# A change to a kernel

A Trainium2 kernel in Tile for eight cores. Each change is traced through the code before it is run; then its result is given, and at the end why.

## The inputs

From the reference program:

~~~python
kernel_name = 'mk_metaformer_d1_conv_nhwc512_r4_652646'
~~~

The reference program's inputs, by name, type and shape, before any split over the cores:

~~~text
x: bfloat16 [1, 32, 128, 128]
L0_conv_z2: bfloat16 [1, 32, 128, 128]
L0_conv_z3: bfloat16 [1, 32, 128, 128]
L0_conv_ln1_w: bfloat16 [32]
L0_conv_ln1_b: bfloat16 [32]
L0_conv_ln2_w: bfloat16 [32]
L0_conv_ln2_b: bfloat16 [32]
L0_conv_ln3_w: bfloat16 [32]
L0_conv_ln3_b: bfloat16 [32]
L0_conv_ln5_w: bfloat16 [32]
L0_conv_ln5_b: bfloat16 [32]
L0_conv_l1_w: bfloat16 [32, 32]
L0_conv_l1_b: bfloat16 [32]
L0_conv_l2_w: bfloat16 [32, 32]
L0_conv_l2_b: bfloat16 [32]
L0_conv_l3_w: bfloat16 [32, 32]
L0_conv_l3_b: bfloat16 [32]
L0_conv_l4_w: bfloat16 [32, 32]
L0_conv_l4_b: bfloat16 [32]
L0_conv_l5_w: bfloat16 [32, 32]
L0_conv_l5_b: bfloat16 [32]
L0_conv_g1_w: bfloat16 [32, 32]
L0_conv_g1_b: bfloat16 [32]
L0_conv_g2_w: bfloat16 [32, 32]
L0_conv_g2_b: bfloat16 [32]
L0_conv_g3_w: bfloat16 [32, 32]
L0_conv_g3_b: bfloat16 [32]
L0_conv_g4_w: bfloat16 [32, 32]
L0_conv_g4_b: bfloat16 [32]
L0_conv_g5_w: bfloat16 [32, 32]
L0_conv_g5_b: bfloat16 [32]
L0_ffn_W_g: bfloat16 [128, 8]
L0_ffn_w1: bfloat16 [8, 128, 512]
L0_ffn_b1: bfloat16 [8, 512]
L0_ffn_w2: bfloat16 [8, 512, 128]
L0_ffn_b2: bfloat16 [8, 128]
~~~

## The kernel

This version passes the check below.

~~~python
import itertools
from concourse import mybir
A = mybir.ActivationFunctionType
PARITY = sum((bin(x).count("1") & 1) << (31 - x) for x in range(32))
I32 = mybir.dt.int32
OP = mybir.AluOpType
BF = mybir.dt.bfloat16
F32 = mybir.dt.float32
AX = mybir.AxisListType
G8 = [list(range(8))]
ROWS = ("core_a", "core_b", "hbm")
PROJ = ["l3", "g3", "l4", "g4", "l1", "g1", "l2", "g2", "g5"]
NORM = [("ln2", 0, 2), ("ln3", 2, 4), ("ln1", 4, 9)]
def input_shard_spec():
    s = (None, None, ROWS, None)
    return {"x": s, "L0_conv_z2": s, "L0_conv_z3": s}
def kernel(tc, ins, outs):
    nc = tc.nc
    V, S, T, P = nc.vector, nc.scalar, nc.tensor, nc.gpsimd
    ins = {k: v[:] for k, v in ins.items()}
    C = {k[len("L0_conv_"):]: v for k, v in ins.items() if k.startswith("L0_conv_")}
    out = outs[0][:]
    def f2(ap):
        return ap.rearrange("p a b -> p (a b)")
    with tc.sbuf_pool(name="sb", bufs=1) as sb, tc.manual_schedule():
        def tl(name, shape, dt=BF):
            return sb.tile(shape, dt, name=name)
        raw = {k: tl("raw_" + k, [128, 4, 128]) for k in ("x", "z2", "z3")}
        wr_ = tl("wraw", [33, 9, 32])
        lnw = tl("lnw", [32, 3])
        lnb = tl("lnb", [32, 3])
        gb = tl("gb", [128, 1])
        w5r = tl("w5r", [128, 4, 32])
        ln5w = tl("ln5w", [128, 4])
        w5 = tl("w5", [32, 32])
        ln5b = tl("ln5b", [32, 1])
        wg = tl("wg", [128, 8])
        b2 = tl("b2", [16, 128])
        b2d = tl("b2d", [16, 2, 128])
        w1r = tl("w1r", [128, 8, 512])
        w1 = tl("w1", [128, 8, 512])
        w2 = tl("w2", [128, 8, 4, 128])
        XT = [2, 1, 1]
        xs = [tl("xs%d" % k, [128, 8, 16, XT[k], 4]) for k in range(3)]
        xr = [tl("xr%d" % k, [128, 8, 16, XT[k], 4]) for k in range(3)]
        zs = tl("zs", [128, 4, 128])
        zr = tl("zr", [128, 4, 128])
        ob = [tl("ob%d" % g, [128, 128]) for g in range(4)]
        full = [tl("full%d" % k, [128, 8, 2, 128]) for k in range(2)]
        S.preload_act_table_set("natural_log_exp_and_others")
        def load(k, src):
            nc.sync.dma_start(out=f2(raw[k][:]), in_=src.rearrange("o c (a g) j -> a (o c) (g j)", a=4))
        def loadw(m):
            nc.sync.dma_start(out=wr_[0:32, m, :], in_=C[PROJ[m] + "_w"])
        def loadb(m, eng=P):
            eng.dma_start(out=wr_[32:33, m, :], in_=C[PROJ[m] + "_b"].unsqueeze(0))
        load("x", ins["x"])
        load("z2", C["z2"])
        load("z3", C["z3"])
        for m in (1, 0):
            loadw(m)
            loadb(m, nc.sync)
        for m in (3, 2):
            loadw(m)
            loadb(m, nc.sync)
        for m in (5, 4, 7, 6):
            loadw(m)
        loadb(7, nc.sync)
        loadw(8)
        loadb(8, nc.sync)
        w1v = ins["L0_ffn_w1"].rearrange("e h f -> h e f")
        nc.sync.dma_start(out=w1r[:, 0:2], in_=w1v[:, 0:2])
        nc.sync.dma_start(out=w1[127:128], in_=ins["L0_ffn_b1"].unsqueeze(0))
        nc.sync.dma_start(out=w1r[:, 2:4], in_=w1v[:, 2:4])
        nc.sync.dma_start(out=w5[:], in_=C["l5_w"])
        nc.sync.dma_start(out=ln5b[:], in_=C["ln5_b"].unsqueeze(1))
        nc.sync.dma_start(out=w1r[:, 4:8], in_=w1v[:, 4:8])
        nc.sync.dma_start(out=wg[:], in_=ins["L0_ffn_W_g"])
        nc.sync.dma_start(out=b2[:], in_=ins["L0_ffn_b2"].unsqueeze(0).broadcast_to([2, 8, 128]))
        pi = tl("pi", [128, 32], I32)
        ci = tl("ci", [128, 32], I32)
        qi = tl("qi", [128, 16], I32)
        par = tl("par", [128, 32], I32)
        P.iota(pi[:], pattern=[[0, 32]], base=0, channel_multiplier=1)
        P.iota(ci[:], pattern=[[1, 32]], base=0, channel_multiplier=0)
        P.iota(par[:], pattern=[[0, 32]], base=PARITY, channel_multiplier=0)
        P.iota(qi[:], pattern=[[-8, 16]], base=0, channel_multiplier=1)
        cw = tl("cw", [33, 3, 4, 32])
        for q, n in enumerate(["ln2", "ln3", "ln1"]):
            P.dma_start(out=lnw[:, q:q + 1], in_=C[n + "_w"].unsqueeze(1))
        for q, n in enumerate(["ln2", "ln3", "ln1"]):
            P.dma_start(out=lnb[:, q:q + 1], in_=C[n + "_b"].unsqueeze(1))
        ones = tl("ones", [128, 128])
        V.memset(ones[:], 1.0)
        junk = tl("junk", [128, 512])
        V.memset(junk[:], 0.0)
        uni = tl("uni", [128, 4, 32])
        V.memset(uni[:], 0.0)
        V.memset(uni[:, :, 0:1], 1.0 / 128)
        p1 = pi[:, 0:1]
        hv = tl("hv", [128, 32], I32)
        pm_ = tl("pm_", [128, 4], I32)
        V.tensor_tensor(hv[:], pi[:], ci[:], OP.bitwise_and)
        V.tensor_scalar(pm_[:, 0:1], p1, 5, None, OP.logical_shift_right)
        V.tensor_tensor(hv[:], par[:], hv[:], OP.logical_shift_left)
        bd4 = tl("bd4", [128, 4])
        V.tensor_tensor(bd4[:], ci[:, 0:4], pm_[:, 0:1].broadcast_to([128, 4]), OP.is_equal)
        V.tensor_scalar(hv[:], hv[:], -2147483648, 0x3F800000, OP.bitwise_and, OP.bitwise_or)
        had = hv[:].bitcast(F32)
        bd1 = tl("bd1", [128, 4, 32])
        V.tensor_copy(bd1[:], bd4[:].unsqueeze(2).broadcast_to([128, 4, 32]))
        hbd = tl("hbd", [128, 4, 32])
        V.tensor_mul(hbd[:], had.unsqueeze(1).broadcast_to([128, 4, 32]), bd1[:])
        V.memset(hbd[:, :, 0:1], 0.0)
        e0 = tl("e0", [128, 2, 16])
        V.tensor_scalar(e0[:, 0], qi[:], 0.0, None, OP.is_equal)
        V.tensor_scalar(e0[:, 1], qi[:], 7.0, None, OP.is_equal)
        ev = tl("ev", [128, 1], F32)
        no0 = tl("no0", [128, 1], F32)
        b4 = tl("b4", [128, 4, 8])
        hs = tl("hs", [32, 32])
        eps = tl("eps", [128, 2], F32)
        V.memset(eps[:, 0:1], 1e-5)
        V.memset(eps[:, 1:2], 1e-6)
        e5, e6 = eps[:, 0:1], eps[:, 1:2]
        selt = tl("selt", [128, 4, 128])
        seltv = selt[:].rearrange("p g (a c) -> p (g a) c", c=32)
        S.mul(cw[32:33], uni[32:33].unsqueeze(1).broadcast_to([1, 3, 4, 32]), 128.0)
        S.copy(seltv, e0[:, 0].unsqueeze(2).broadcast_to([128, 16, 32]))
        S.copy(seltv[:, :, 0], e0[:, 1])
        mi = tl("mi", [128, 16], F32)
        mip = tl("mip", [128, 4, 4])
        mi32 = tl("mi32", [128, 8, 16])
        m128 = mi32[:].rearrange("p r i -> p (r i)")
        bd = tl("bd", [128, 9, 4, 32])
        t1 = tl("t1", [128, 512])
        loadb(5)
        ident = tl("ident", [128, 128])
        xm1 = tl("xm1", [128, 512], F32)
        sel5 = tl("sel5", [16, 4, 4, 32])
        cp = tl("cp", [128, 1], F32)
        k5 = tl("k5", [128, 4, 16, 32])
        wgc = tl("wgc", [128, 8])
        g5 = tl("g5", [128, 512], F32)
        cg = tl("cg", [128, 512], F32)
        x1 = tl("x1", [128, 4, 128], F32)
        tn = tl("tn", [128, 4, 128])
        st = tl("st2", [128, 4, 6], F32)
        mv = tl("mv2", [128, 4, 2], F32)
        rx = tl("rx2", [128, 4], F32)
        def f4(ap):
            return ap.rearrange("p r i t c -> p r (i t c)")
        def f3(ap):
            return ap.rearrange("p r g j -> p r (g j)")
        cc_ = tc.collective(replica_groups=G8, sems=8,
                            shared_outs=[f4(xr[0][:]), f4(xr[1][:]), f4(xr[2][:]), f2(zr[:]), f3(full[0][:]), f3(full[1][:])])
        with cc_ as cc:
          with tc.psum_pool(name="ps1", bufs=1) as ps, tc.sbuf_pool(name="wk", bufs=1) as wk:
            def bank(name, b=None):
                if b is None:
                    return ps.tile([128, 512], F32, name=name, tag="t%d" % next(rot), bufs=1)
                return ps.tile([128, 512], F32, name=name, tag="t%d" % b, bufs=1)
            rot = itertools.cycle(range(7))
            pj = ps.tile([128, 512], F32, name="pj", tag="j", bufs=1)
            def warm(k, n=512):
                for q in range(k):
                    T.matmul(pj[:, 0:n], ones[:], junk[:, 0:n], start=True, stop=True)
            warm(2)
            dd = [bank("d%d" % k, k) for k in (1, 2, 3)]
            def unit(k):
                for q in range(k):
                    T.matmul(dd[q][:], f2(uni[:]), ones[:].unsqueeze(1).broadcast_to([128, 4, 128]), start=True, stop=False)
            def centre(src, n, b, k=1):
                d = dd[b - 1]
                for g in range(k):
                    w = 512 // k
                    T.matmul(d[:, w * g:w * g + w], f2(hbd[:]), f2(src[:])[:, w * g:w * g + w], start=False, stop=(g == k - 1))
                dt = wk.tile([128, 4, 128], BF, name="dt_" + n)
                S.copy(f2(dt[:]), d[:])
                if n == "z3":
                    sq = wk.tile([128, 4, 128], BF, name="sq_" + n)
                    S.activation(f2(sq[:]), d[:], A.Square)
                    return dt, sq
                return dt
            def square(dt, n):
                sq = wk.tile([128, 4, 128], BF, name="sq_" + n)
                V.tensor_mul(f2(sq[:]), f2(dt[:]), f2(dt[:]))
                return sq
            def var(sqs, n, b):
                k = len(sqs)
                v = bank("v_" + n, b)
                for q, sq in enumerate(sqs):
                    for g in range(4):
                        T.matmul(v[32 * g:32 * g + 32, 128 * q:128 * q + 128], f2(b4[:]), sq[:, g, :], start=(q == 0),
                                 stop=(q == k - 1), tile_position=(0, 32 * g))
                ln = wk.tile([128, k, 128], F32, name="ln_" + n)
                S.activation(f2(ln[:]), v[:, 0:128 * k], A.Ln, bias=ev[:])
                rs = wk.tile([128, k, 128], BF, name="rs_" + n)
                S.activation(f2(rs[:]), f2(ln[:]), A.Exp, scale=-0.5)
                return rs
            def select(rs, n, b):
                r = bank("r_" + n, b)
                for g in range(4):
                    T.matmul(r[:, 128 * g:128 * g + 128], selt[:, g, :], rs[:], start=(g == 0), stop=(g == 3))
                return r
            def scale(d, r, n):
                a = wk.tile([128, 4, 128], BF, name="a_" + n)
                V.tensor_mul(f2(a[:]), f2(d[:]), r[:])
                return a
            def foldmm(a, b, k):
                pw = bank("pw%d" % a, k)
                pwv = pw[:, 0:32 * (b - a)].rearrange("p (m c) -> p m c", c=32)
                todo = [(q, max(a, lo), min(b, hi)) for q, (n, lo, hi) in enumerate(NORM) if max(a, lo) < min(b, hi)]
                for q, l, h in todo:
                    T.matmul(pwv[:, l - a:h - a], f2(cw[:, q]), wr_[:, l:h, :], start=(l == a), stop=(h == b))
                return pwv
            def fold(a, b, pwv, eng=V):
                eng.tensor_mul(bd[:, a:b], pwv.unsqueeze(2).broadcast_to([128, b - a, 4, 32]),
                             bd1[:].unsqueeze(1).broadcast_to([128, b - a, 4, 32]))
            xt = raw["x"]
            st0 = wk.tile([128, 4, 6], F32, name="st")
            mv0 = wk.tile([128, 4, 2], F32, name="mv")
            for g in range(4):
                V.bn_stats(st0[:, g, :], xt[:, g, :])
            for g in range(4):
                V.bn_aggr(mv0[:, g, :], st0[:, g, :])
            V.tensor_scalar(hs[:], hbd[0:32, 0], 1.0 / 32, None, OP.mult)
            V.tensor_scalar(pm_[:, 1:2], p1, 31, None, OP.bitwise_and)
            V.tensor_scalar(pm_[:, 2:3], p1, 7, None, OP.bitwise_and)
            V.tensor_scalar(no0[:], pm_[:, 1:2], 0.0, 1.0 / 1024, OP.not_equal, OP.mult)
            V.tensor_scalar(ev[:], pm_[:, 2:3], 7.0, 1e-5, OP.is_equal, OP.max)
            V.tensor_scalar(b4[:], bd1[:, :, 0:8], no0[:], None, OP.mult)
            V.memset(b4[:, :, 7:8], 0.0)
            P.tensor_mul(cw[0:32], hs[:].unsqueeze(1).unsqueeze(1).broadcast_to([32, 3, 4, 32]),
                         lnw[:].unsqueeze(2).unsqueeze(3).broadcast_to([32, 3, 4, 32]))
            P.tensor_copy(cw[0:32, :, :, 0], lnb[:].unsqueeze(2).broadcast_to([32, 3, 4]))
            loadb(4)
            loadb(6)
            P.dma_start(out=w5r[:], in_=C["l5_w"].rearrange("(r a) d -> r a d", a=4).unsqueeze(1).broadcast_to([8, 16, 4, 32]))
            P.dma_start(out=ln5w[:], in_=C["ln5_w"].rearrange("(r a) -> r a", a=4).unsqueeze(1).broadcast_to([8, 16, 4]))
            P.dma_start(out=gb[:], in_=C["l5_b"].unsqueeze(0).unsqueeze(2).broadcast_to([4, 32, 1]))
            P.affine_select(out=ident[:], in_=ones[:], pattern=[[-1, 128]], compare_op=OP.is_equal,
                            fill=0.0, base=0, channel_multiplier=1)
            drop = tl("drop", [128, 128])
            P.affine_select(out=drop[:], in_=ident[:], pattern=[[0, 128]], compare_op=OP.not_equal,
                            fill=-1.0, base=-127, channel_multiplier=1)
            P.memset(drop[:, 127:128], 0.0)
            lx0 = wk.tile([128, 4], F32, name="lx")
            S.activation(lx0[:], mv0[:, :, 1], A.Ln, bias=e6)
            rx0 = wk.tile([128, 4], F32, name="rx")
            S.activation(rx0[:], lx0[:], A.Exp, scale=-0.5)
            unit(3)
            d2 = centre(raw["z2"], "z2", 1)
            d3, s3 = centre(raw["z3"], "z3", 2)
            warm(2)
            xn = wk.tile([128, 4, 128], BF, name="xn")
            for g in range(4):
                V.tensor_scalar(xn[:, g, :], xt[:, g, :], mv0[:, g, 0:1], rx0[:, g:g + 1], OP.subtract, OP.mult)
            s2 = square(d2, "z2")
            dx = centre(xn, "x", 3, 4)
            warm(2)
            rs = var([s2, s3], "z", 4)
            V.tensor_scalar(pm_[:, 3:4], p1, 15, None, OP.bitwise_and)
            V.tensor_tensor(mi[:], ci[:, 0:16], pm_[:, 3:4].broadcast_to([128, 16]), OP.is_equal)
            V.tensor_copy(mip[:], mi[:].rearrange("p (a g) -> p g a", g=4))
            sx = square(dx, "x")
            pwa = foldmm(0, 2, 6)
            fold(0, 2, pwa)
            warm(2)
            rsx = var([sx], "x", 5)
            pwc = foldmm(2, 4, 3)
            fold(2, 4, pwc)
            a2 = scale(d2, select(rs[:, 0], "z2", 0), "z2")
            r_3 = select(rs[:, 1], "z3", 1)
            r_x = select(rsx[:, 0], "x", 2)
            S.preload_act_table_set("exp_and_others")
            def main(a, m, b):
                dst = bank("pr%d" % m, b)
                for g in range(4):
                    o = dst[:].rearrange("p (s i g c) -> p g i s c", s=8, i=4, g=4)[:, g]
                    T.matmul(o, a[:, g, :], bd[:, m].rearrange("p i c -> p (i c)"), start=(g == 0), stop=(g == 3))
                return dst
            def gate(dst, lin, g, name):
                th = wk.tile([128, 512], F32, name="th_" + name)
                S.activation(th[:], g[:], A.Tanh, scale=0.5)
                V.scalar_tensor_tensor(dst.rearrange("p s i c -> p (s i) c"), th[:].rearrange("p (x c) -> p x c", c=4), 1.0,
                                       lin[:].rearrange("p (x c) -> p x c", c=4), OP.add, OP.mult)
            def send(k):
                inc = cc.remote_dma_broadcast_einops(f4(xr[k][:]), f4(xs[k][:]), remote_sem=cc.sems[k],
                                                     rearrange="R p S f -> S p R f")
                cc.wait_inc(cc.sems[k], inc, acquire=[f4(xr[k][:])])
            bk = {}
            pwb = foldmm(4, 6, 6)
            fold(4, 6, pwb)
            warm(1)
            bk[1] = main(a2, 1, 3)
            bk[0] = main(a2, 0, 4)
            ax = scale(dx, r_x, "x")
            a3 = scale(d3, r_3, "z3")
            pwd = foldmm(6, 8, 5)
            bk[5] = main(ax, 5, 6)
            bk[4] = main(ax, 4, 2)
            gate(xs[0][:, :, :, 0, :], bk[0], bk[1], "p2")
            pws = wk.tile([128, 2, 32], BF, name="pws")
            S.copy(pws[:], pwd)
            fold(6, 8, pws[:], P)
            pwe = foldmm(8, 9, 5)
            gate(xs[1][:, :, :, 0, :], bk[4], bk[5], "z12")
            pwt = wk.tile([128, 1, 32], BF, name="pwt")
            S.copy(pwt[:], pwe)
            fold(8, 9, pwt[:], P)
            P.tensor_mul(w5r[:], w5r[:], ln5w[:].unsqueeze(2).broadcast_to([128, 4, 32]))
            wc = tl("wc", [32, 4, 32])
            P.tensor_copy(wc[:], w5[:].unsqueeze(1).broadcast_to([32, 4, 32]))
            P.tensor_scalar(mi32[:], mi[:].unsqueeze(1).broadcast_to([128, 8, 16]), 1.0 / 32, None, OP.mult)
            send(1)
            bk[3] = main(a3, 3, 0)
            bk[2] = main(a3, 2, 1)
            gate(xs[0][:, :, :, 1, :], bk[2], bk[3], "p3")
            send(0)
            bk[7] = main(ax, 7, 3)
            bk[6] = main(ax, 6, 4)
            def k5slab(eng, a):
                eng.tensor_mul(k5[:, a], w5r[:, a].unsqueeze(1).broadcast_to([128, 16, 32]),
                               mip[:].rearrange("p g a -> p (g a)").unsqueeze(2).broadcast_to([128, 16, 32]))
            gate(xs[2][:, :, :, 0, :], bk[6], bk[7], "z13")
            send(2)
            pg = bank("pg", 6)
            T.matmul(pg[:], bd[:, 8].rearrange("p i c -> p (i c)"), f2(ax[:]), start=True, stop=True)
            S.activation(g5[:], pg[:], A.Tanh, scale=0.5)
            S.preload_act_table_set("natural_log_exp_and_others")
            pq = bank("pq")
            for a in range(4):
                T.matmul(pq[:, 0:32], m128, w5r[:, a, :], start=(a == 0), stop=(a == 3))
            V.tensor_sub(w5r[:], w5r[:], pq[:, 0:32].unsqueeze(1).broadcast_to([128, 4, 32]))
            P.tensor_scalar(sel5[:].rearrange("p g a c -> p (g a) c"),
                            mip[0:16].rearrange("p g a -> p (g a)").unsqueeze(2).broadcast_to([16, 16, 32]), 0.5, None, OP.mult)
            k5slab(P, 0)
            k5slab(P, 1)
            def prep(e, eng=S):
                pf = bank("pf")
                T.matmul(pf[:], drop[:], w1r[:, e, :], start=True, stop=True)
                if eng is V:
                    V.tensor_copy(w1[0:127, e], pf[0:127])
                else:
                    S.copy(w1[0:127, e], pf[0:127])
            def zc(t, k, c):
                return t[:, :, :, k, c].rearrange("p r i -> p (r i)")
            zt = wk.tile([128, 4, 128], BF, name="zt")
            for h in range(2):
                ptr = bank("ptr")
                for c in range(2):
                    T.matmul(ptr[:, 128 * c:128 * c + 128], zc(xr[1], 0, 2 * h + c), ident[:], start=(c == 0), stop=(c == 1))
                (V.tensor_copy, S.copy)[h](f2(zt[:, 2 * h:2 * h + 2]), ptr[:, 0:256])
            pk = bank("pk")
            T.matmul(pk[:, 0:1], f2(wc[:]), ln5b[:], start=True, stop=True)
            V.tensor_scalar(cp[:], pk[:, 0:1], gb[:], 0.5, OP.add, OP.mult)
            prep(0)
            pz = [bank("pz%d" % h) for h in range(2)]
            for h in range(2):
                for c in range(2):
                    T.matmul(pz[h][:, 128 * c:128 * c + 128], zc(xr[0], 0, 2 * h + c), zt[:, 2 * h + c, :],
                             start=(c == 0), stop=False)
            for h in range(2):
                for c in range(2):
                    T.matmul(pz[h][:, 128 * c:128 * c + 128], zc(xr[2], 0, 2 * h + c), zc(xr[0], 1, 2 * h + c),
                             start=False, stop=(c == 1))
            V.tensor_scalar(f2(zs[:, 0:2]), pz[0][:, 0:256], 0.25, None, OP.mult)
            S.activation(f2(zs[:, 2:4]), pz[1][:, 0:256], A.Copy, scale=0.25)
            prep(1)
            prep(2)
            prep(3)
            prep(4)
            inc = cc.remote_dma_broadcast_einops(f2(zr[:]), f2(zs[:]), remote_sem=cc.sems[3],
                                                 rearrange="R (S a) f -> S (R a) f")
            m8 = tl("m8", [16, 2], F32)
            P.affine_select(out=m8[:], in_=ones[0:16, 0:2], pattern=[[-8, 2]], compare_op=OP.is_ge, fill=0.0, base=0,
                            channel_multiplier=1)
            P.affine_select(out=m8[:], in_=m8[:], pattern=[[8, 2]], compare_op=OP.is_ge, fill=0.0, base=7,
                            channel_multiplier=-1)
            P.memset(t1[:], 1.0)
            P.tensor_mul(b2d[:], b2[:].unsqueeze(1).broadcast_to([16, 2, 128]), m8[:].unsqueeze(2).broadcast_to([16, 2, 128]))
            P.memset(w2[0:1, 0, 0, 0:1], 0.0)
            P.memset(w2[0:1, 4, 0, 0:1], 0.0)
            w2v = ins["L0_ffn_w2"].rearrange("e (p c) h -> p e c h", c=4)
            nc.sync.dma_start(out=w2[:, 0:4], in_=w2v[:, 0:4])
            nc.sync.dma_start(out=w2[:, 4:8], in_=w2v[:, 4:8])
            P.tensor_scalar(xm1[:], f2(raw["x"][:]), -1.0, None, OP.add)
            cc.wait_inc(cc.sems[3], inc, acquire=[f2(zr[:])])
            k5slab(V, 2)
            k5slab(V, 3)
            warm(2)
            pm = bank("pm")
            for c in range(4):
                T.matmul(pm[:, 0:128], m128, zr[:, c, :], start=(c == 0), stop=(c == 3))
            p5 = bank("p5")
            for g in range(4):
                for c in range(4):
                    T.matmul(p5[:, 128 * g:128 * g + 128], k5[:, c, 4 * g:4 * g + 4, :].rearrange("p i c -> p (i c)"),
                             zr[:, c, :], start=(c == 0 and g == 0), stop=(c == 3 and g == 3))
            d5 = wk.tile([128, 4, 128], BF, name="d5")
            sq5 = wk.tile([128, 4, 128], BF, name="sq5")
            for h in range(2):
                V.tensor_sub(d5[:, 2 * h:2 * h + 2], zr[:, 2 * h:2 * h + 2], pm[:, 0:128].unsqueeze(1).broadcast_to([128, 2, 128]))
                if h == 0:
                    S.activation(sq5[:, 0:2], d5[:, 0:2], A.Square)
                else:
                    V.tensor_mul(sq5[:, 2:4], d5[:, 2:4], d5[:, 2:4])
            pv = bank("pv")
            for c in range(4):
                T.matmul(pv[:, 0:128], m128, sq5[:, c, :], start=(c == 0), stop=(c == 3))
            qq = wk.tile([128, 512], F32, name="qq")
            V.scalar_tensor_tensor(qq[:], g5[:], 1.0, p5[:], OP.add, OP.mult)
            V.tensor_scalar(cg[:], g5[:], 1.0, cp[:], OP.add, OP.mult)
            l5 = wk.tile([128, 128], F32, name="l5")
            S.activation(l5[0:16], pv[0:16, 0:128], A.Ln, bias=eps[0:16, 0:1])
            r5 = wk.tile([16, 128], BF, name="r5")
            S.activation(r5[:], l5[0:16], A.Exp, scale=-0.5)
            prep(5)
            prep(6)
            pr = [bank("pr%d" % k) for k in range(2)]
            for g in range(4):
                T.matmul(pr[g > 0][:, 128 * g:128 * g + 128], sel5[:, g].rearrange("p a c -> p (a c)"), r5[:],
                         start=(g < 2), stop=(g in (0, 3)))
            zz = tl("zz", [128, 512], F32)
            ez = tl("ez", [128, 512], F32)
            u = tl("u", [128, 512], F32)
            H = [slice(0, 128), slice(128, 256), slice(256, 512)]
            h0, h1, h2 = H
            lx = wk.tile([128, 1], F32, name="lx2")
            x1f = f2(x1[:])
            def u_(h):
                V.scalar_tensor_tensor(u[:, h], zz[:, h], 0.0, xm1[:, h], OP.max, OP.add)
            def x1_(h):
                V.scalar_tensor_tensor(x1f[:, h], ez[:, h], 1.0, u[:, h], OP.min, OP.add)
            def warmat(k):
                V.memset(junk[:, 0:2], 0.0)
                warm(k)
            def zz_(h):
                V.tensor_mul(zz[:, h], qq[:, h], pr[h.start > 0][:, h])
            def cg_(h):
                V.tensor_add(zz[:, h], zz[:, h], cg[:, h])
            def ez_(h):
                S.activation(ez[:, h], zz[:, h], A.Exp)
            def stat(g):
                V.bn_stats(st[:, g, :], x1[:, g, :])
            def aggr(g):
                V.bn_aggr(mv[:, g, :], st[:, g, :])
            zz_(h0)
            zz_(h1)
            cg_(h0)
            ez_(h0)
            zz_(h2)
            u_(h0)
            pwg = bank("pwg")
            T.matmul(pwg[:, 0:8], drop[:], wg[:], start=True, stop=True)
            prep(7)
            warm(9)
            x1_(h0)
            cg_(h1)
            ez_(h1)
            stat(0)
            cg_(h2)
            aggr(0)
            S.activation(lx[:], mv[:, 0:1, 1], A.Ln, bias=e5)
            ez_(h2)
            S.activation(rx[:, 0:1], lx[:], A.Exp, scale=-0.5)
            u_(h1)
            x1_(h1)
            S.preload_act_table_set("gelu_and_others")
            V.tensor_scalar(tn[:, 0, :], x1[:, 0, :], mv[:, 0, 0:1], rx[:, 0:1], OP.subtract, OP.mult)
            V.tensor_copy(wgc[:], pwg[:, 0:8])
            stat(1)
            aggr(1)
          vb = tl("vb", [128, 4], F32)
          yb = tl("yb", [128, 4], F32)
          tb = tl("tb", [128, 4], F32)
          acc = tl("acc", [128, 4, 128], F32)
          wr = tl("wr", [128, 4, 8], F32)
          with tc.psum_pool(name="ps3", bufs=1, reuse_waits="tile") as ps, tc.sbuf_pool(name="wk3", bufs=1) as wk:
            def dn(name):
                return ps.tile([128, 4, 128], F32, name=name, tag="dn", bufs=3)
            def misc(name):
                return ps.tile([128, 4, 128], F32, name=name, tag="misc", bufs=1)
            def tokens(gs):
                n = len(gs)
                pt = misc("pt")
                for q, g in enumerate(gs):
                    T.matmul(pt[:, q, :], tn[:, g, :], ident[:], start=(q == 0), stop=(q == n - 1))
                V.tensor_copy(t1[0:127, 128 * gs[0]:128 * (gs[0] + n)], f2(pt[0:127, 0:n, :]))
            wb = wk.tile([128, 4, 8], BF, name="wb")
            P.memset(wb[:], 0.0)
            def router(gs):
                k, n = gs[0], len(gs)
                G = slice(k, k + n)
                W = [128, n, 8]
                def t(name, sh=W):
                    return wk.tile(sh, F32, name=name + str(k))
                pl = misc("pl")
                for q, g in enumerate(gs):
                    T.matmul(pl[:, 0, 8 * q:8 * q + 8], t1[:, 128 * g:128 * g + 128], wgc[:], start=(q == 0), stop=(q == n - 1))
                mx, sh, th, mk, den, ex, sm = t("mx"), t("sh"), t("th"), t("mk"), t("den"), t("ex"), t("sm", [128, n])
                lg = pl[:, 0, 0:8 * n].rearrange("p (g e) -> p g e", g=n)
                for q in range(n):
                    V.max(mx[:, q, :], lg[:, q, :])
                yield
                V.tensor_sub(sh[:], lg, mx[:, :, 0:1].broadcast_to(W))
                yield
                S.activation(th[:], sh[:], A.Tanh, scale=0.5)
                V.tensor_tensor(mk[:], lg, mx[:, :, 1:2].broadcast_to(W), OP.is_ge)
                yield
                V.tensor_scalar(den[:], th[:], -1.0, 1.0, OP.mult, OP.add)
                yield
                V.reciprocal(den[:], den[:])
                yield
                V.scalar_tensor_tensor(ex[:], th[:], 1.0, den[:], OP.add, OP.mult)
                yield
                V.reduce_sum(sm[:], ex[:], axis=AX.X)
                V.tensor_mul(ex[:], ex[:], mk[:])
                yield
                V.reciprocal(sm[:], sm[:])
                yield
                V.tensor_mul(wr[:, G], ex[:], sm[:].unsqueeze(2).broadcast_to(W))
                yield
                V.tensor_copy(wb[:, G], wr[:, G])
            def stats(gs, h, eng):
                G = slice(gs[0], gs[0] + len(gs))
                if h:
                    u_(h)
                    yield
                    x1_(h)
                    yield
                    for g in gs:
                        stat(g)
                        yield
                    for g in gs:
                        aggr(g)
                    yield
                V.tensor_scalar(vb[:, G], mv[:, G, 1], 1e-5, None, OP.add)
                yield
                V.tensor_scalar(tb[:, G].bitcast(I32), vb[:, G].bitcast(I32), 1, None, OP.logical_shift_right)
                yield
                V.tensor_scalar(yb[:, G].bitcast(I32), tb[:, G].bitcast(I32), -1, 0x5F3759DF, OP.mult, OP.add)
                yield
                for q in range(2):
                    eng.tensor_mul(tb[:, G], yb[:, G], yb[:, G])
                    yield
                    eng.tensor_mul(tb[:, G], tb[:, G], vb[:, G])
                    yield
                    eng.tensor_scalar(tb[:, G], tb[:, G], -0.5, 1.5, OP.mult, OP.add)
                    yield
                    eng.tensor_mul(rx[:, G] if q == 1 else yb[:, G], tb[:, G], yb[:, G])
                    yield
                for g in gs:
                    V.tensor_scalar(tn[:, g, :], x1[:, g, :], mv[:, g, 0:1], rx[:, g:g + 1], OP.subtract, OP.mult)
                yield
            def run(first, other):
                for q in first:
                    next(other, None)
            def b2t(gs):
                m = 8 * len(gs)
                pt = misc("pwt")
                T.matmul(pt[0:m, 0, :], f2(wb[:, gs[0]:gs[-1] + 1]), ident[:], start=True, stop=True)
                wt = wk.tile([m, 128], BF, name="wt%d" % gs[0])
                V.tensor_copy(wt[:], pt[0:m, 0, :])
                return wt
            def b2part(gs, wt):
                k, m, n = gs[0], 8 * len(gs), len(gs)
                G = slice(gs[0], gs[-1] + 1)
                pb = misc("pb")
                T.matmul(f2(pb[:, 0:n]), wt[:], f2(b2d[:]) if n == 2 else b2[0:8], start=True, stop=True)
                V.tensor_add(acc[:, G] if k > 1 else ob[k][:].unsqueeze(1), acc[:, G], pb[:, 0:n])
            def up(gs, e):
                n = 128 * len(gs)
                hh = wk.tile([128, 4, n], BF, name="hh", tag="hh%d" % len(gs), bufs=5)
                fs = 512 // n
                for h in range(4 // fs):
                    pu = ps.tile([128, fs, n], F32, name="pu", tag="up", bufs=4)
                    for f in range(fs):
                        T.matmul(pu[:, f, :], w1[:, e].rearrange("p (f c) -> p c f", c=4)[:, fs * h + f],
                                 t1[:, 128 * gs[0]:128 * gs[0] + n], start=(f == 0), stop=(f == fs - 1))
                    S.activation(hh[:, fs * h:fs * h + fs], pu[:], A.Gelu)
                return hh
            quad = []
            def down(gs, e, hh):
                four = len(gs) == 1 and gs[0] < 2
                if not four or not quad:
                    quad[:] = [(dn("pd"), e)]
                pd, e0 = quad[0]
                q0 = e - e0
                last = not four or q0 == 3
                for q, g in enumerate(gs):
                    for f in range(4):
                        T.matmul(pd[:, q0 + q, :], hh[:, f, 128 * q:128 * q + 128], w2[:, e, f, :],
                                 start=(f == 0 and q == 0 and q0 == 0), stop=(f == 3 and g == gs[-1] and last))
                if not last:
                    return
                quad.clear()
                full_banks.append((gs, e0, e, pd))
                if not four:
                    flush()
            full_banks = []
            def flush(fill=iter(())):
                gs, e0, e, pd = full_banks.pop(0)
                for k in range(e0, e + 1):
                    for q, g in enumerate(gs):
                        V.scalar_tensor_tensor(ob[g][:] if k == 7 and g > 1 else acc[:, g, :], pd[:, k - e0 + q, :],
                                               wr[:, g, k:k + 1], (acc if k else x1)[:, g, :], OP.mult, OP.add)
                        next(fill, None)
            def gather(sem, dst, src):
                inc = cc.remote_dma_broadcast_einops(dst, src, remote_sem=cc.sems[sem], repeat="R p f -> S p R f")
                cc.wait_inc(cc.sems[sem], inc, acquire=[dst])
            def store(k):
                ov = out.rearrange("o c (r a q g) j -> q a (o c) r (g j)", r=8, a=4, q=2)[k]
                for a in range(4):
                    (nc.sync, P)[a % 2].dma_start(out=ov[a], in_=f3(full[k][32 * a:32 * a + 32]))
            seq = [((g,), e) for g in (0, 1) for e in range(8)] + [((2, 3), e) for e in range(6)]
            seq += [((2,), 6), ((2,), 7), ((3,), 6), ((3,), 7)]
            tokens((0,))
            s1, s2 = stats((1,), None, V), stats((2, 3), h2, P)
            ra = router((0,))
            next(ra)
            next(s1)
            hs = [up(*seq[0])]
            next(ra)
            next(s1)
            next(ra)
            next(s1)
            hs += [up(*seq[1]), up(*seq[2])]
            for q in range(4):
                next(s1)
            s2a = itertools.islice(s2, 18)
            for q, _ in enumerate(ra):
                next(s1, None)
                if q % 2:
                    next(s2a)
            rb = router((1,))
            rc = router((2, 3))
            steps = {0: [(s1, 99)], 5: [(s2a, 99)], 8: [(rb, 13)], 10: [(s2, 99)], 16: [(rc, 13)]}
            nxt = 3
            late = {13: [(0,)], 17: [(1,)], 18: [(2, 3)]}
            for n, (gs, e) in enumerate(seq):
                while nxt < min(n + 4, len(seq)) and n >= {8: 6, 16: 12}.get(nxt, 0):
                    hs.append(up(*seq[nxt]))
                    nxt += 1
                if n == 5:
                    tokens((1,))
                    flush(s2a)
                    next(rb)
                if n == 8:
                    flush(rb)
                if n == 11:
                    tokens((2, 3))
                    next(rc)
                if n == 12:
                    flush(rc)
                if n == 16:
                    flush(rc)
                down(gs, e, hs[n])
                for gen, k in steps.get(n, ()):
                    for q in range(k):
                        if next(gen, gen) is gen:
                            break
                for q in late.get(n, ()):
                    b2part(q, b2t(q))
                    if q[0] < 2:
                        gather(4 + q[0], full[0][:, :, q[0], :], ob[q[0]][:])
                        if q[0]:
                            store(0)
                if e == 7 and gs[0] > 1:
                    for g in gs:
                        gather(4 + g, full[g // 2][:, :, g % 2, :], ob[g][:])
                    if gs[-1] % 2:
                        store(1)
~~~

## The check

Each version is built for the chip and then run in the instruction-level simulator with its race detector on. The run must end, and the outputs must be finite and agree with the reference within bounds. A version can fail by a data race, a semaphore race, a deadlock, NaN or inf, wrong values, a read of memory that it has not written, or a refusal by the build. The simulator fills memory that was never written with NaN and refuses most reads of bytes that still belong to an earlier tile. Tile gives a tile its slot at its first write; tiles of one tag take their slots in the order in which the code first writes them, while other ready work may be reordered; a deadlock over slots is found when the kernel is built.

## Change 1, to the kernel above

~~~diff
--- before.py
+++ after.py
@@ -629,18 +629,18 @@
             hs += [up(*seq[1]), up(*seq[2])]
             for q in range(4):
                 next(s1)
-            s2a = itertools.islice(s2, 18)
+            s2a = itertools.islice(s2, 16)
             for q, _ in enumerate(ra):
                 next(s1, None)
                 if q % 2:
                     next(s2a)
             rb = router((1,))
             rc = router((2, 3))
-            steps = {0: [(s1, 99)], 5: [(s2a, 99)], 8: [(rb, 13)], 10: [(s2, 99)], 16: [(rc, 13)]}
+            steps = {0: [(s1, 99)], 5: [(s2a, 99)], 9: [(s2, 99), (rb, 13)], 15: [(rc, 13)]}
             nxt = 3
-            late = {13: [(0,)], 17: [(1,)], 18: [(2, 3)]}
+            late = {12: [(0,)], 17: [(1,)], 18: [(2, 3)]}
             for n, (gs, e) in enumerate(seq):
-                while nxt < min(n + 4, len(seq)) and n >= {8: 6, 16: 12}.get(nxt, 0):
+                while nxt < min(n + 4, len(seq)) and n >= {8: 6, 16: 13}.get(nxt, 0):
                     hs.append(up(*seq[nxt]))
                     nxt += 1
                 if n == 5:
@@ -649,13 +649,14 @@
                     next(rb)
                 if n == 8:
                     flush(rb)
-                if n == 11:
+                if n == 12:
                     tokens((2, 3))
-                    next(rc)
-                if n == 12:
-                    flush(rc)
+                    flush(rb)
+                if n == 14:
+                    for q in range(4):
+                        next(rc)
                 if n == 16:
-                    flush(rc)
+                    flush()
                 down(gs, e, hs[n])
                 for gen, k in steps.get(n, ()):
                     for q in range(k):
~~~

### Trace

1. The diff, hunk by hunk.
 - `islice(s2, 18)` becomes `16`: fewer segments of the statistics generator for tokens (2,3) run early. Touches `st`, `mv`, `vb`, `tb`, `yb`, `rx`, `tn`.
 - `steps`: the end of `rb` moves from n=8 to n=9, the end of `s2` from 10 to 9, the end of `rc` from 16 to 15. Touches `wr`, `wb`.
 - `late`: `b2part` and `gather` for token 0 move from 13 to 12. Touches tag `misc`, `ob[0]`, `full[0]`, `cc.sems[4]`.
 - The gate of `up` for `seq[16]` goes from 12 to 13. Touches `t1`, tags `up` and `hh2`.
 - `tokens((2, 3))` moves from 11 to 12, `flush(rb)` replaces `flush(rc)`, four `next(rc)` come at 14, and a plain `flush()` at 16. Touches `misc`, `dn`, `t1`.

2. Count of `s2`. With `h` set the yields are `u_`, `x1_`, two `stat` and one after both `aggr`: 5. Then `vb`, `tb`, `yb` make 8, two Newton rounds of four make 16, and the `tn` writes make 17. So 16 trips end exactly after `eng.tensor_mul(rx[:, G] if q == 1 ...)`, and only the `tn` segment is left. The old 18 took everything.

3. Who consumes the 16? `router` has 9 yields; three `next(ra)` come before the loop, so the loop sees q=0..5 and calls `next(s2a)` at q=1,3,5: three. A bare `next` there could raise if exhausted, but 3 is below 16. `flush(s2a)` at n=5 takes four (bank of e 0..3, one token), total 7, and `steps[5]` takes the remaining 9. At n=9 `(s2, 99)` resumes `s2` itself: trip 17 writes `tn[:, 2:4]`, trip 18 ends and the loop breaks. Exhausting an `islice` at its count does not take an extra item from `s2`, so nothing is lost.

4. First read of `tn[:, 2:4]`: `tokens((2, 3))` at n=12, in `T.matmul(pt[:, q, :], tn[:, g, :], ident[:], ...)`. The writes stand at n=9. They need `rx[:, 2:4]`, written on P in `steps[5]`; Tile tracks that cross-engine edge from the tile accesses. Written before read.

5. `t1[:, 256:512]`. Does an `up` for (2,3) precede its tokens? At n=12 the loop is `while nxt < min(16, 26)`, so it stops at nxt=16. At n=13 the bound is 17, nxt=16, and `n >= 13` holds: `up(seq[16])` follows the n=12 copy `V.tensor_copy(t1[0:127, 256:512], ...)`. Row 127 is the 1.0 from `P.memset(t1[:], 1.0)`. The new gate therefore admits `seq[16]` just after its data and does not skip an index: `hs[16]` exists well before `down` at n=16.

6. `rb` and its `wr[:, 1]`. Segment 1 runs at n=5 after `tokens((1,))`; `flush(rb)` at n=8 takes four more (segments 2 to 5); the body has ten segments, and `(rb, 13)` at n=9 runs 6 to 10. First read of `wr[:, 1, k]` outside `router`: the flush at n=12 for the bank of n=8..11. The flush at n=8 handles e=4..7 of token 0 and reads `wr[:, 0]`, finished by the `ra` loop. `flush(rb)` at n=12 meets an exhausted generator, and `next(fill, None)` absorbs that.

7. `rc`. Four calls at n=14 run segments 1 to 4: the logits matmul and `max`, the subtraction, the tanh with `is_ge`, and `den`. The matmul reads `t1` from n=12 and `wgc`. `steps[15]` runs the other six, so `wr[:, 2:4]` and `wb[:, 2:4]` are complete at n=15. The first reader outside `router` is the `flush()` inside `down` at n=16, and `b2t((2, 3))` at n=18. Could the plain `next(rc)` raise? Four trips against nine yields do not. `flush()` at n=16 has the default empty iterator, whose `next(fill, None)` returns None.

8. Tag `misc`, one slot, in code order: `pl` of `rb` (n=5, last read `mk` in segment 3 at n=8), `pt` (n=12, copied at once), `pwt` and `pb` (late 12, each read at once), `pl` of `rc` (n=14, last read of `lg` in segment 3, also at n=14), then `pwt` and `pb` at 17 and 18. Question: can a new write wait on a reader placed after it? At every turnover the last reader stands earlier in the code, so program order itself satisfies all waits; had `rc` taken only one segment at 14 with something else in between, this would matter.

9. Tag `dn`, three slots. First writes at n=0, 4, 8, 12, 16, 17, 18. The n=12 tile takes the slot freed by the flush at 5; n=16 the one freed at 8; n=17 the one freed at 12, where `flush(rb)` still stands before; n=18 the one freed by `flush()` at 16. `full_banks` holds one entry at each pop: appended at 3, 7, 11, 15 and popped at 5, 8, 12, 16. The bank appended by `down` at 16 comes after the pop, so `pop(0)` never takes a wrong bank. Tags `up` (4) plus `dn` (3) plus `misc` (1) make eight PSUM banks, unchanged.

10. Token 0 at n=12. `b2part` reads `acc[:, 0]`, final after the flush at n=8 (k=7 goes to `acc` because g is not above 1). `wb[:, 0]` was written by the `ra` loop. It writes `ob[0]` and calls `gather(4, ...)` into `full[0][:, :, 0, :]`. After the collective's opening, which lists it in `shared_outs`, nothing earlier touches `full[0]`, and `sems[4]` has this single use. Does the earlier wait block an engine that must feed it? The lines of `wait_inc` are not printed, so which queue waits is not known. The sender's inputs all precede the call, and all P work of `s2` lies before n=12, so no printed producer comes after it. `store(0)` remains at 17, after both gathers.

11. Token 1: late 17 reads `acc[:, 1]` after the flush at n=16 for e=4..7, and e=0..3 at n=12. The chain `acc if k else x1` keeps its k order. Tokens 2 and 3 are accumulated from n=16 as before. At late 18 `b2part((2, 3))` adds to `acc` between k=2 and k=3, which is additive and unaltered.

12. Engine neighbours. The moved VectorE work sits among the same tiles, and same-engine read-after-write needs a semaphore according to the Trainium skill's VectorE page; the dependencies go through tiles that Tile tracks, and no wait is written by hand in this section besides `cc.wait_inc`. ScalarE's added neighbour is the `rc` tanh at n=14 between Gelu calls; `tanh` was between Gelus before too, and its scale and operands are the same. No operand shape or memory changes.

13. Weighing. Every moved producer still stands before its first reader, and slot turnover follows program order. The riskiest new access is `up(seq[16])` at n=13 reading `t1[:, 256:512]`, closed by `tokens((2, 3))` under `if n == 12`; next is `tn` left to `(s2, 99)` at n=9. The forecast is that the version passes.

Verdict before the run: it passes the check (chance of passing: 93 in 100).

### Result

The version passed the check.

## Why change 1 passed

A near version deadlocked:

~~~text
concourse.bass_interp.DeadlockException: Deadlock detected!
Tile pwt_898 (needed by I-899, InstMatmult from kernel.py::563) is waiting for a slot of tag 'misc' of pool 'ps3' (bufs=1); all of that tag's slots are held by pl_868.
If the tiles on a line above must be live at the same time, raise bufs= for their tag or give some of them another tag.
Core 0, ins I-901, InstTensorCopy from kernel.py::565 deadlocked waiting for instruction I-899, InstMatmult from kernel.py::563 to complete in instruction I-901
Core 0, ins I-903, InstMatmult from kernel.py::571 deadlocked waiting for instruction I-901, InstTensorCopy from kernel.py::565 to complete in instruction I-903
[cut]
~~~

From that version to this one:

~~~diff
--- before.py
+++ after.py
@@ -639,5 +639,5 @@
             steps = {0: [(s1, 99)], 5: [(s2a, 99)], 9: [(s2, 99), (rb, 13)], 15: [(rc, 13)]}
             nxt = 3
-            late = {13: [(0,)], 17: [(1,)], 18: [(2, 3)]}
+            late = {12: [(0,)], 17: [(1,)], 18: [(2, 3)]}
             for n, (gs, e) in enumerate(seq):
                 while nxt < min(n + 4, len(seq)) and n >= {8: 6, 16: 13}.get(nxt, 0):
@@ -653,6 +653,5 @@
                     tokens((2, 3))
                     flush(rb)
-                    next(rc)
-                if n == 15:
+                if n == 14:
                     for q in range(4):
                         next(rc)
~~~

The place most likely to break is the single slot of `misc`. `router` writes `pl` in its first segment; the last read of `lg` is `mk` in the third. Until that read is done `pl` holds the slot, and no other `misc` tile may be first written.

Here `if n == 14:` with `for q in range(4):` runs segments 1 to 4 together, so `mk` is traced before the next `misc` tile, the `pwt` of `late` at n=17. Token 0's `pwt` and `pb` come at n=12, before `pl` exists.

The near version called `next(rc)` at n=12 and resumed `rc` at n=15. In between, `late` at 13 called `b2t`, whose `pwt` needs the slot. The message says so: `pwt_898` waits while all slots are held by `pl_868`. I-899 cannot write, and I-901, the copy out of `pwt`, waits for it. Likely the remaining reads of `pl`, traced at n=15, stand behind that blocked VectorE copy, which closes the circle; the printed part of the message does not name them.

The kernel before the change took one segment at n=11, but `flush(rc)` at n=12 ran segments 2 to 5, so `mk` came before `pwt` at 13. The rule, one slot with first writes in code order, comes from the code's `bufs=1`, the stated Tile rule and the message.

The trace in hindsight. Step 8 decided it: it set the last read of `lg` against the next `misc` tile and named the failing variant, `rc` taking "only one segment" with another tile in between.

Step 1 is false on `s2`: its end moves from n=5 to n=9, not "from 10 to 9". The generator has 17 yields, so the old `islice(s2, 18)` ran it to its end in `steps[5]`, as step 2 says, and the old `(s2, 99)` at n=10 found nothing left. The conclusion stands, because n=9 still precedes `tokens((2, 3))` at n=12.

Step 9 is false in one list: "First writes at n=0, 4, 8, 12, 16, 17, 18". From n=16 `four` is false, so each of n=16 to 25 opens a `dn` tile: 14 in all, with 19 to 25 missing. Each of those is flushed inside its own `down`, so the conclusion stands.

Step 10 left open which queue waits in `cc.wait_inc`, resting on unprinted lines. By default it executes nothing and holds no engine; later accesses to the `acquire` buffer wait. The passing run settles for the simulator that the earlier gather is sound; the chip is not run.

To carry over. When a generator's segments are moved among other users of a one-slot tag, check that the last read of its tile is traced before the next tile of that tag is first written.
